# A change to a kernel

A Trainium2 kernel in raw Bass. Each change is traced through the code before it is run; then its result is given, and at the end why.

## The inputs

From the reference program:

~~~python
kernel_name = 'mk_gps_d2_gnn_r32_3c14df'
~~~

The reference program's inputs, by name, type and shape:

~~~text
x: float32 [3125, 256]
src: int32 [50000]
dst: int32 [50000]
L0_gnn_W: float32 [256, 256]
L0_gnn_att_src: float32 [256]
L0_gnn_att_dst: float32 [256]
L0_gnn_bias: float32 [256]
L0_gnn_W_ih: float32 [1024, 256]
L0_gnn_W_hh: float32 [1024, 256]
L0_mix_w_qkv: float32 [256, 768]
L0_mix_b_qkv: float32 [768]
L0_mix_kln_g: float32 [32]
L0_mix_kln_b: float32 [32]
L0_mix_vln_g: float32 [32]
L0_mix_vln_b: float32 [32]
L0_mix_w1: float32 [256, 256]
L0_mix_b1: float32 [256]
L0_mix_w2: float32 [256, 256]
L0_mix_b2: float32 [256]
L0_ffn_gate_w: float32 [256, 8]
L0_ffn_gate_b: float32 [8]
L0_ffn_W1: float32 [8, 256, 512]
L0_ffn_b1: float32 [8, 512]
L0_ffn_W2: float32 [8, 512, 256]
L0_ffn_b2: float32 [8, 256]
L1_gnn_W: float32 [256, 256]
L1_gnn_attn_l: float32 [8, 32]
L1_gnn_attn_r: float32 [8, 32]
L1_mix_Wqkv: float32 [256, 768]
L1_mix_Wproj: float32 [256, 256]
L1_mix_bproj: float32 [256]
L1_mix_ln_g: float32 [256]
L1_mix_ln_b: float32 [256]
L1_mix_Wg1: float32 [256, 64]
L1_mix_bg1: float32 [64]
L1_mix_Wg2: float32 [64, 256]
L1_mix_bg2: float32 [256]
L1_ffn_Wg: float32 [256, 8]
L1_ffn_bg: float32 [8]
L1_ffn_W1: float32 [8, 256, 512]
L1_ffn_b1: float32 [8, 512]
L1_ffn_W2: float32 [8, 512, 256]
L1_ffn_b2: float32 [8, 256]
~~~

## The kernel

This version passes the check below. Parts that the changes do not touch are left out, as marked.

~~~python
from contextlib import ExitStack
import concourse.bass as bass
from concourse import mybir
F32 = mybir.dt.float32
BF16 = mybir.dt.bfloat16
I32 = mybir.dt.int32
I16 = mybir.dt.int16
ALU = mybir.AluOpType
ACT = mybir.ActivationFunctionType
AX = mybir.AxisListType
MAX = bass.bass_isa.ReduceOp.max
N, E = 3125, 50000
P, NT = 125, 25
D = 256
KD = D // 128
HEADS, HC = 8, 32
NE, HID = 8, 512
# ... lines 18 to 25 left out
BW = 4
# ... lines 27 to 31 left out
ROWS = 128
NB = (2 * N + NE * (ROWS - 1)) // ROWS
EC = E // P
class Chain:
    def __init__(self, eng, sem, per):
        self.eng, self.sem, self.per = eng, sem, per
        self.base, self.n = 0, 0
    def step(self, t):
        self.base, self.n = t * self.per, 0
    def link(self, ins):
        ins.then_inc(self.sem, 1)
        self.n += 1
        self.eng.wait_ge(self.sem, self.base + self.n)
    def close(self):
        assert self.n == self.per, self.n
class Stage(ExitStack):
    def __init__(self, nc):
        super().__init__()
        self.nc, self.sems = nc, []
    def sem(self, name):
        self.sems.append(self.nc.alloc_semaphore(name))
        return self.sems[-1]
    def __exit__(self, *error):
        super().__exit__(*error)
        if not error[0]:
            self.nc.clear_and_free_semaphores(self.sems)
            self.nc.all_engine_barrier()
class Memory:
    pass
def table_width(H):
    return D + 2 if H == 1 else D + H
def tile_cols(t):
    return bass.ds(t * P, P)
def valid(t):
    return not isinstance(t, int) or 0 <= t < NT
def pipelined(eng, body, lag, slots=2):
    first = 1 + (lag + 1) // 2 if slots == 2 else -(-(lag + 2) // slots)
    for t in range(slots * first):
        body(t, t % slots)
    with eng.Fori(first, NT // slots) as b:
        for u in range(slots):
            body(b * slots + u, u)
    for t in range(NT // slots * slots, NT + lag):
        body(t, t % slots)
def wait_count(eng, sem, value):
    if not isinstance(value, int) or value > 0:
        eng.wait_ge(sem, value)
def row_of(t3, t):
    return t3[:, bass.ds(t, 1), :].rearrange("p a d -> p (a d)")
def by_feature(bank):
    return bank[:, 0:KD * 128].rearrange("p (k n) -> p k n", k=KD)[:, :, 0:P]
# ... lines 83 to 89 left out
    c.link(pool.affine_select(out=m.before[:, :], in_=m.before[:, :], pattern=[[1, P]],
                              compare_op=ALU.is_ge, fill=0.0, base=-1, channel_multiplier=-1))
    c.link(pool.memset(m.headmask[:, :], 1.0))
    hm = m.headmask[:, :].rearrange("p (g c) -> p g c", c=HC)
    c.link(pool.affine_select(out=hm, in_=hm, pattern=[[-HC, 4], [0, HC]], compare_op=ALU.is_ge,
                              fill=0.0, base=0, channel_multiplier=1))
    c.link(pool.affine_select(out=hm, in_=hm, pattern=[[HC, 4], [0, HC]], compare_op=ALU.is_ge,
                              fill=0.0, base=HC - 1, channel_multiplier=-1))
# ... lines 98 to 103 left out
def edge_tables(nc, m, src, dst, x, w):
    C = 5
    SPLIT = 14
    with Stage(nc) as c:
        def sb(n, s, d=F32):
            return c.enter_context(nc.sbuf_tensor(n, s, d))
        def sem(n):
            return c.sem(n)
# ... lines 112 to 117 left out
        first = sb("edge_first", [128, NT + 1])
# ... lines 119 to 134 left out
        half = sb("edge_half", [P, NT])
        bits = sb("edge_bits", [P, NT], I32)
        other = sb("edge_other", [P, NT])
        shifted = sb("edge_shifted", [P, NT])
        loaded, chain, counted, summed = sem("edge_loaded"), sem("edge_chain"), sem("edge_counted"), sem("edge_summed")
        joined, stored, setup, tabled, turned = sem("edge_joined"), sem("edge_stored"), sem("edge_setup"), sem("edge_tabled"), sem("edge_turned")
        rows_set, last_set = sem("edge_rows_set"), sem("edge_last_set")
        node_in, flipped, node_kept, meaned, counts_out, const_set = [
            sem("edge_" + n) for n in ("node_in", "flipped", "node_kept", "meaned", "counts_out", "const_set")]
        ident_set, bias_set, ones_set, signed = [sem("edge_" + n) for n in ("ident_set", "bias_set", "ones_set", "signed")]
        x_in = [sem(f"edge_x_in{i}") for i in range(NT // C)]
        x_rows = x.rearrange("(t p) d -> p t d", p=P)
        with nc.Block() as block:
# ... lines 148 to 160 left out
            def _(sp):
# ... lines 162 to 170 left out
                sp.dma_start(m.edges[E:E + PAD, :].rearrange("(p c) x -> p c x", p=128), pad[:, :, :]).then_inc(stored, 16)
                sp.wait_ge(stored, 48)
            @block.gpsimd
            def _(pool):
                pool.memset(next_first[:, :], N).then_inc(last_set, 1)
# ... lines 176 to 185 left out
            def _(v):
# ... lines 187 to 198 left out
                v.memset(cnt[:, 0:1], 0.0).then_inc(counted, 1)
# ... lines 200 to 203 left out
                v.tensor_scalar(cnt[:, SPLIT:NT + 1], cnt[:, SPLIT:NT + 1], -0.5, 0.5 * EC, ALU.mult, ALU.add).then_inc(counted, 1)
                for b in range(KD):
                    v.wait_ge(flipped, b + 1)
                    v.tensor_copy(m.nodew[:, b, :], m.bank[2 + b][:, 0:D + 2]).then_inc(node_kept, 1)
                for i in range(NT // C):
                    v.wait_ge(x_in[i], 32)
                    for t in range(i * C, (i + 1) * C):
# ... lines 211 to 217 stand in the diff
                k.link(v.tensor_copy(unordered[:, :], m.bank[0][0:1, 64:66]))
                v.wait_ge(setup, 4)
                k.link(v.tensor_copy(start_i[:, :], first[:, 0:NT]))
                k.link(v.tensor_scalar(start_i[:, :], start_i[:, :], 9, None, ALU.arith_shift_right))
                k.link(v.tensor_copy(start[:, :], start_i[:, :]))
# ... lines 223 to 234 left out
                v.wait_ge(turned, 1)
                v.tensor_copy(m.steps[:, :, :].rearrange("o x g -> o (x g)"), m.bank[1][0:1, 0:512]).then_inc(rows_set, 1)
            @block.tensor
            def _(pe):
# ... lines 239 to 247 left out
                pe.wait_ge(ones_set, 1)
                pe.wait_ge(counted, 2)
# ... lines 250 to 254 left out
                ins.then_inc(turned, 1)
        order_edges(nc, m, c, unordered, pairs, dstf, first)
def order_edges(nc, m, c, unordered, pairs, dstf, first):
    def sb(n, s, d=F32):
        return c.enter_context(nc.sbuf_tensor("order_" + n, s, d))
# ... lines 260 to 267 left out
    low_set, chain, owned, ranked, placed, moved, gone, go = [
        c.sem("order_" + n) for n in ("low_set", "chain", "owned", "ranked", "placed", "moved", "gone", "go")]
    def flags(eng):
        _, r = nc.values_load_multi_w_load_instructions(unordered[0:1, 0:2], engines=[eng.engine], min_val=0, max_val=P)
        return r[0] + r[1]
    with nc.Block() as block:
# ... lines 274 to 287 left out
        def _(v):
            with v.If(flags(v) > 0):
                k = Chain(v, chain, 8)
                v.wait_ge(low_set, 1)
                v.tensor_copy(front[:, :], first[0:P, 0:NT]).then_inc(low_set, 1)
                v.wait_ge(low_set, 2)
                with v.Fori(0, EC) as i:
                    k.step(i)
                    k.link(v.tensor_scalar(reached[:, :], low[:, :], dstf[:, bass.ds(i, 1)], None, ALU.is_le))
# ... lines 297 to 305 left out
                    k.link(v.tensor_copy(pair[:, :], pairs[:, bass.ds(i, 1), :].rearrange("p a x -> p (a x)")))
                    v.sem_inc(placed, 1)
                    k.close()
        @block.tensor
        def _(pe):
            with pe.If(flags(pe) > 0):
                with pe.Fori(0, EC) as i:
# ... lines 313 to 320 stand in the diff
    k.link(v.tensor_scalar(half, half, 0.5, None, ALU.mult))
    k.link(v.tensor_tensor(half, half, half, ALU.mult))
    k.link(v.tensor_tensor(other, stats[:, :, 2], stats[:, :, 5], ALU.add))
    k.link(v.scalar_tensor_tensor(var, other, 1.0 / D, half, ALU.mult, ALU.add))
def normalise(nc, m, tag):
    with Stage(nc) as c:
        half, other, shifted = [c.enter_context(nc.sbuf_tensor(tag + n, [P, NT], F32)) for n in ("_half", "_other", "_shifted")]
        bits = c.enter_context(nc.sbuf_tensor(tag + "_bits", [P, NT], I32))
        meaned, rooted = c.sem(tag + "_meaned"), c.sem(tag + "_rooted")
# ... lines 330 to 336 stand in the diff
        return c.enter_context(nc.sbuf_tensor(n, s, F32))
    m.nodew = sb("w0_node", [128, KD, D + 2])
    m.gatew = sb("w0_gates", [128, KD, 3 * D])
    m.gbias = sb("w0_gbias", [P, D])
# ... lines 341 to 359 left out
    for x, n in enumerate(("g", "b")):
        for h in range(4):
            jobs.append((m.kgb[h * HC:(h + 1) * HC, x:x + 1], w["L0_mix_kln_" + n].rearrange("(c o) -> c o", o=1)))
        jobs.append((m.vgb[:, x, :].rearrange("p (h c) -> p h c", c=HC),
                     w["L0_mix_vln_" + n].rearrange("(o c) -> o c", o=1).to_broadcast([4, HC]).partition_broadcast(128)))
    return jobs + [(m.w1[:, :, :], w["L0_mix_w1"].rearrange("(k p) d -> p k d", p=128)),
                   (m.w2[:, :, :], w["L0_mix_w2"].rearrange("(k p) d -> p k d", p=128)),
                   (m.b1[:, :], w["L0_mix_b1"].rearrange("(k p) -> p k", p=128)),
                   (m.b2[:, :], w["L0_mix_b2"].partition_broadcast(P)),
                   (gn[:, 0:2, :], w["L0_gnn_W_ih"][0:D, :].rearrange("(k p) d -> p k d", p=128)),
# ... lines 370 to 502 stand in the diff
    LOAD = 8
    LATE = 4
    with Stage(nc) as c:
        def sb(n, s, d=F32):
            return c.enter_context(nc.sbuf_tensor(tag + n, s, d))
        def sem(n):
            return c.sem(tag + n)
        rows = sb("_rows", [128, R, BW, W])
# ... lines 511 to 515 left out
        if H == 1:
            wts = sb("_wts", [128, 2, BW, 1])
            won = sb("_won", [128, 2, BW, P])
            ident = sb("_ident", [128, 128], BF16)
# ... lines 520 to 527 left out
        landed, freed, split, split_chain, marked, turned, kept, scored, zchain, zed, exped, weighed, summed, added = [
            sem(n) for n in ("_landed", "_freed", "_split", "_split_chain", "_marked", "_turned", "_kept", "_scored", "_zchain", "_zed",
# ... lines 530 to 540 left out
        def valid(p):
            return 0 <= p < STEPS
        def column(eng, kind, top):
            held = {}
            def of(i):
                lo = i // LOAD * LOAD
# ... lines 547 to 554 left out
        with nc.Block() as block:
            @block.sync
            def _(sp):
                done = summed if H == 1 else weighed
                last_of = column(sp, DONE, STEPS)
                for q in range(NBLK):
                    last = last_of(q - LATE) if 0 <= q - LATE < NBLK - R else None
                    sp.wait_ge(gathered[q % R], (q // R + 1) * (16 * BW))
                    sp.sem_inc(landed, 1)
                    if last is not None:
                        sp.wait_ge(done, last)
                        sp.sem_inc(freed, 1)
            @block.gpsimd
            def _(pool):
                for q in range(NBLK):
                    if q == R:
                        bounds.gpsimd(pool)
                    if q >= R:
                        pool.wait_ge(freed, q - R + 1)
                    for w in range(BW):
                        at = (q * BW + w) * 2
                        pool.indirect_dma_start(rows[:, q % R, w, :], None, m.table[H],
                                                bass.IndirectOffsetOnAxis(ap=m.eall[:, at:at + 1], axis=0)).then_inc(gathered[q % R], 16)
# ... lines 578 to 676 left out
                def add(p):
                    v.wait_ge(summed, p + 1)
                    v.wait_ge(own_in, min(p + 1, NT))
                    if p > 0:
                        v.wait_ge(added, p)
                    acc = row_of(m.acc[:, :, 0:W], tile_of(p))
                    v.tensor_tensor(acc, acc, sum_banks[p % 2][0:P, 0:W], ALU.add).then_inc(added, 1)
# ... lines 684 to 729 left out
        def sb(n, s):
            return c.enter_context(nc.sbuf_tensor("cell_" + n, s, F32))
        def sem(n):
            return c.sem("cell_" + n)
# ... lines 734 to 740 left out
        inv, agged, tanhed, turned, kept, gated, acted = sem("inv"), sem("agged"), sem("tanhed"), sem("turned"), sem("kept"), sem("gated"), sem("acted")
# ... lines 742 to 807 left out
def experts(nc, m, tag, gw, gb, W1, b1, W2, b2, weighted, jobs, out):
    B, C = 5, 5
    NC = 2 * NT
    SX, SW, SY = 4, 4, 4
    normalise(nc, m, tag + "_ln")
    with Stage(nc) as c:
        def sb(n, s, d=F32):
            return c.enter_context(nc.sbuf_tensor(tag + n, s, d))
        def sem(n):
            return c.sem(tag + n)
        gws = sb("_gws", [128, KD, NE])
        gbs = sb("_gbs", [P, NE])
        shift = sb("_shift", [P, NT])
        xst = sb("_xst", [128, 2, KD, P])
# ... lines 822 to 836 left out
        part = sb("_part", [P, NT, NE])
# ... lines 838 to 841 left out
        first = sb("_first", [128, NE])
# ... lines 843 to 847 left out
        lo = sb("_lo", [P, NC])
        hi = sb("_hi", [P, NC])
# ... lines 850 to 873 left out
        def halves(u, x):
            at = (u % 2 * 2 + x) * C
            return w2_rows[0:P, at:at + C, :]
        loaded, w2_in, b2_in, b1_in, jobs_in, rows_stored, out_stored = [
            sem(n) for n in ("_loaded", "_w2_in", "_b2_in", "_b1_in", "_jobs_in", "_rows_stored", "_out_stored")]
        chain, numbered, normed, turned, staged, logged, kept = [
            sem(n) for n in ("_chain", "_numbered", "_normed", "_turned", "_staged", "_logged", "_kept")]
# ... lines 881 to 886 left out
        yy_in = [sem(f"_yy_in{s}") for s in range(2)]
        flipped, flat, hidden, bent, made, summed, halved, used = [
# ... lines 889 to 896 left out
        with nc.Block() as block:
            @block.sync
            def _(sp):
# ... lines 900 to 904 left out
                for i in range(0, NT, C):
                    sp.wait_ge(normed, i + C)
                    copy_rows(sp, m.xrows.rearrange("(t p) d -> p t d", p=P)[:, i:i + C, :], m.acc[:, i:i + C, 0:D], rows_stored)
# ... lines 908 to 910 left out
                for j in range(NB):
                    s = j % SW
                    if s == 0:
                        e = experts_of(sp, j, SW)
                    if j >= SW:
                        sp.wait_ge(bent, j - SW + 1)
                    sp.dma_start(w1[:, s, :, :], W1[bass.ds(e[s], 1), :, :].rearrange("a (k p) h -> p (a k) h", p=128)).then_inc(w_in[s], 16)
# ... lines 918 to 930 stand in the diff
                    sp.wait_ge(used, NT)
                    copy_rows(sp, out.rearrange("(t p) d -> p t d", p=P)[:, NT - C:NT, :], m.xs[:, NT - C:NT, :], out_stored)
                    sp.wait_ge(out_stored, 32 * (NT // C))
            @block.gpsimd
            def _(pool):
# ... lines 936 to 945 left out
                pool.iota(spare[:, :], pattern=[[ROWS, NB]], base=2 * N + 1, channel_multiplier=1,
                          allow_small_or_imprecise_dtypes=True).then_inc(numbered, 1)
                pool.memset(zero[:, :], 0.0).then_inc(numbered, 1)
                def gather(j):
                    if j >= SX:
                        pool.wait_ge(flipped, j - SX + 1)
                    pool.indirect_dma_start(xb[:, j % SX, :], None, m.xrows,
                                            bass.IndirectOffsetOnAxis(ap=src_i[:, j:j + 1], axis=0)).then_inc(x_in[j % SX], 16)
# ... lines 954 to 966 left out
            def _(pe):
                def turn(t):
                    pe.wait_ge(normed, t + 1)
                    if t >= 2:
                        pe.wait_ge(staged, t - 1)
                    for k in range(KD):
                        ins = pe.transpose(m.bank[t % 2][:, k * 128:k * 128 + P], m.acc[:, t, k * 128:(k + 1) * 128], m.ident[0:P, 0:P])
                    ins.then_inc(turned, 1)
# ... lines 975 to 982 left out
                def rank(i):
                    pe.wait_ge(masked, i + 1)
                    at = both[:, i * B:(i + 1) * B, :].rearrange("p t e -> p (t e)")
# ... lines 986 to 1065 left out
            def _(v):
# ... lines 1067 to 1069 left out
                def norm(t):
                    v.tensor_scalar(m.acc[:, t, 0:D], row_of(m.xs, t), m.rstd[:, t:t + 1], shift[:, t:t + 1],
                                    ALU.mult, ALU.add).then_inc(normed, 1)
# ... lines 1073 to 1140 left out
                for g in range(NC // C):
                    s = g % 2
                    at = slice(g * C, (g + 1) * C)
# ... lines 1144 to 1149 left out
                    v.tensor_tensor(hot_lo[:, s, :, :], lane[:, :].unsqueeze(1).to_broadcast([P, C, 128]),
                                    lo[:, at].unsqueeze(2).to_broadcast([P, C, 128]), ALU.is_equal).then_inc(hot, 1)
# ... lines 1152 to 1172 left out
                def finish(j, e):
                    v.wait_ge(made, j + 1)
                    if j >= SY:
                        v.wait_ge(y_out[j % SY], 16 * (j // SY))
                    v.tensor_tensor(y[:, j % SY, :], out_banks[j % 2][:, 0:D], b2s[:, bass.ds(e, 1), :].rearrange("p a d -> p (a d)"),
                                    ALU.add).then_inc(summed, 1)
                v.wait_ge(b2_in, 16)
                for j in range(NB + 2):
                    if j < NB:
                        lay(j)
                    if j >= 2:
# ... lines 1184 to 1214 stand in the diff
    m.lngT = sb("w1_lng", [128, KD])
    m.lnbT = sb("w1_lnb", [128, KD])
    al = m.al = sb("w1_attn", [128, 2, D])
    jobs = [(m.nodew[:, :, 0:D], w["L1_gnn_W"].rearrange("(k p) d -> p k d", p=128)),
            (al[:, 0, :], w["L1_gnn_attn_l"].rearrange("h c -> (h c)").partition_broadcast(128)),
            (al[:, 1, :], w["L1_gnn_attn_r"].rearrange("h c -> (h c)").partition_broadcast(128)),
# ... lines 1221 to 1247 stand in the diff
    W = D + 2
    C = 5
    with Stage(nc) as c:
        def sb(n, s):
            return c.enter_context(nc.sbuf_tensor("nt0_" + n, s, F32))
        def sem(n):
            return c.sem("nt0_" + n)
        shift = sb("shift", [P, NT])
        xn = sb("xn", [P, 4, D])
        chain, normed, added, turned, staged, rowed, row_kept, moved, ones_set, stored, edges_in = [
            sem(n) for n in ("chain", "normed", "added", "turned", "staged", "rowed", "row_kept", "moved", "ones_set", "stored", "edges_in")]
        table = m.table[1].rearrange("(t p) w -> p t w", p=P)
        with nc.Block() as block:
            @block.vector
            def _(v):
                v.scalar_tensor_tensor(shift[:, :], m.mean[:, :], -1.0, m.rstd[:, :], ALU.mult, ALU.mult).then_inc(chain, 1)
                v.wait_ge(chain, 1)
                def give(i):
                    v.wait_ge(row_kept, (i + 1) * C)
                    v.tensor_copy(m.adm[:, i * C:(i + 1) * C, 0:1], m.acc[:, i * C:(i + 1) * C, D + 1:D + 2]).then_inc(moved, 1)
                    v.wait_ge(moved, i + 1)
                    v.memset(m.acc[:, i * C:(i + 1) * C, D + 1:D + 2], 1.0).then_inc(ones_set, 1)
                for t in range(NT):
                    if t >= 4:
                        v.wait_ge(turned, t - 3)
                        v.wait_ge(added, t - 3)
                    v.tensor_scalar(xn[:, t % 4, :], m.xs[:, t, :], m.rstd[:, t:t + 1], shift[:, t:t + 1],
                                    ALU.mult, ALU.add).then_inc(normed, 1)
                    if t >= C and t % C == 4:
                        give(t // C - 1)
                    if t >= 1:
                        v.wait_ge(normed, t)
                        v.tensor_tensor(m.xs[:, t - 1, :], m.xs[:, t - 1, :], xn[:, (t - 1) % 4, :], ALU.add).then_inc(added, 1)
                v.wait_ge(normed, NT)
                v.tensor_tensor(m.xs[:, NT - 1, :], m.xs[:, NT - 1, :], xn[:, (NT - 1) % 4, :], ALU.add).then_inc(added, 1)
# ... lines 1283 to 1286 left out
            def _(a):
                for t in range(NT + 2):
                    if t < NT:
                        a.wait_ge(turned, t + 1)
                        a.activation(m.xT[:, :, tile_cols(t)], by_feature(m.bank[t % 2]), ACT.Copy).then_inc(staged, 1)
                    if t >= 2:
                        a.wait_ge(rowed, t - 1)
                        a.activation(m.acc[:, t - 2, 0:W], m.bank[2 + t % 2][0:P, 0:W], ACT.Copy).then_inc(row_kept, 1)
# ... lines 1295 to 1313 left out
            def _(sp):
                sp.dma_start(m.eall[:, :].rearrange("p (q x) -> p q x", x=2 * BW),
                             m.edges[0:NBLK * BLOCK, :].rearrange("(q p w) x -> p q (w x)", p=128, w=BW)).then_inc(edges_in, 16)
                for to, of in jobs:
                    sp.dma_start(to, of).then_inc(jobs_in, 16)
                for i in range(NT // C):
                    sp.wait_ge(ones_set, i + 1)
                    copy_rows(sp, table[:, i * C:(i + 1) * C, :], m.acc[:, i * C:(i + 1) * C, 0:table_width(1)], stored)
                sp.wait_ge(stored, 32 * (NT // C))
class Mix0:
    G = 2 * HEADS
    NUM, DEN = 9, 5
    B = 5
    KV = 8
    W = 129
    KEYS = 4
# ... lines 1330 to 1333 left out
    def __init__(self, nc, m, c, weights_in, loads):
        def sb(n, s, d=F32):
            return c.enter_context(nc.sbuf_tensor("mix0_" + n, s, d))
# ... lines 1337 to 1339 left out
        self.var = sb("var", [P, 2, self.B, self.G])
        self.rs = sb("rs", [P, 2, self.B, self.G])
        self.bits = sb("bits", [P, self.B, self.G], I32)
        self.part = sb("part", [P, self.B, self.G])
# ... lines 1344 to 1362 left out
        first = self.KEYS + (self.B - 1) * self.NUM // self.DEN + 5
# ... lines 1364 to 1369 left out
        m, kv, W = self.m, self.kv, self.W
# ... lines 1371 to 1469 left out
        for late, lo, hi in ((22, 0, self.BENT), (34, self.BENT, NT)):
# ... lines 1471 to 1547 left out
        var, rs, part = self.var[:, b % 2, :, :], self.rs[:, b % 2, :, :], self.part[:, :, :]
# ... lines 1549 to 1563 left out
        gain, shift = [m.vgb[:, x, :].unsqueeze(1).to_broadcast([128, KD, 128]) for x in range(2)]
# ... lines 1565 to 1576 left out
class Mix1:
    KEYS = 2
# ... lines 1579 to 1582 left out
    B = 5
    def __init__(self, nc, m, c):
        def sb(n, s, d=F32):
            return c.enter_context(nc.sbuf_tensor("mix1_" + n, s, d))
# ... lines 1587 to 1592 left out
        self.part = sb("part", [128, KD, NT])
        self.den = sb("den", [128, KD])
        self.zeros = sb("zeros", [P, 128])
        self.bias = sb("bias", [128, KD])
# ... lines 1597 to 1735 left out
        def sb(n, s):
            return c.enter_context(nc.sbuf_tensor("fin1_" + n, s, F32))
        def sem(n):
            return c.sem("fin1_" + n)
        rden = sb("rden", [P, NT, HEADS])
        e = sb("e", [P, 4, D])
        chain, inverted, scaled, lowered, exped, lifted, added = [
            sem(n) for n in ("chain", "inverted", "scaled", "lowered", "exped", "lifted", "added")]
        with nc.Block() as block:
            @block.gpsimd
            def _(pool):
                pool.wait_ge(inverted, 1)
                for t in range(NT):
                    o = m.acc[:, t, 0:D].rearrange("p (h c) -> p h c", c=HC)
                    pool.tensor_tensor(o, o, rden[:, t, :].unsqueeze(2).to_broadcast([P, HEADS, HC]), ALU.mult).then_inc(scaled, 1)
            @block.scalar
            def _(a):
                for t in range(NT + 1):
                    if t < NT:
                        a.wait_ge(scaled, t + 1)
                        if t >= 4:
                            a.wait_ge(lifted, t - 3)
                        a.activation(e[:, t % 4, :], m.acc[:, t, 0:D], ACT.Relu, scale=-1.0).then_inc(lowered, 1)
                    if t >= 1:
                        a.wait_ge(lowered, t)
                        a.activation(e[:, (t - 1) % 4, :], e[:, (t - 1) % 4, :], ACT.Exp, scale=-1.0).then_inc(exped, 1)
# ... lines 1762 to 1776 left out
def copy_rows(eng, to, of, sem):
    eng.dma_start(to[0:112], of[0:112]).then_inc(sem, 16)
    eng.dma_start(to[112:P], of[112:P]).then_inc(sem, 16)
def root_of(v, k, root, shifted, var, bits, part):
    k.link(v.tensor_scalar(shifted, var, EPS, None, ALU.add))
    k.link(v.tensor_scalar(bits, shifted.bitcast(I32), 1, None, ALU.arith_shift_right))
    k.link(v.tensor_scalar(root.bitcast(I32), bits, -1.0, float(0x5F3759DF), ALU.mult, ALU.add))
    for _ in range(3):
        k.link(v.scalar_tensor_tensor(part, shifted, -0.5, root, ALU.mult, ALU.mult))
        k.link(v.tensor_tensor(part, part, root, ALU.mult))
        k.link(v.scalar_tensor_tensor(root, part, 1.5, root, ALU.add, ALU.mult))
class Bounds:
    def __init__(self, nc, m, c, tag, H, rooms):
        def sb(n, s, d=F32):
            return c.enter_context(nc.sbuf_tensor(tag + "_b" + n, s, d))
        def sem(n):
            return c.sem(tag + "_b" + n)
# ... lines 1794 to 1799 left out
        W = table_width(H)
        self.nc, self.m, self.H = nc, m, H
# ... lines 1802 to 1819 left out
            sem(n) for n in ("_chain", "_ended", "_crossed", "_toped", "_spreaded", "_far_set", "_link_up", "_hot", "_turned", "_fetched",
                             "_widened", "_spread", "_bound", "_go")]
    def flag(self, eng):
        _, r = self.nc.values_load_multi_w_load_instructions(self.far[0:1, 0:1], engines=[eng.engine], min_val=0, max_val=1)
# ... lines 1824 to 1835 left out
        m, H, one, wide = self.m, self.H, self.one, self.wide
# ... lines 1837 to 1853 left out
        nc, m, H = self.nc, self.m, self.H
# ... lines 1855 to 1876 left out
        nc, m, H = self.nc, self.m, self.H
# ... lines 1878 to 1915 left out
def program(nc, w, out):
    m = Memory()
    m.edges = nc.dram_tensor("edge_list", [E + PAD, 2], I32).ap()
    m.table = {H: nc.dram_tensor(f"table{H}", [N, table_width(H)], F32).ap() for H in (1, HEADS)}
    m.xrows = nc.dram_tensor("xrows", [N, D], F32).ap()
    m.yrows = nc.dram_tensor("yrows", [2 * N + NB * ROWS, D], F32).ap()
    with ExitStack() as c:
        c.enter_context(nc.allow_non_contiguous_dma(reason="biases of a few hundred elements, one per partition"))
        def sb(n, s, d=F32):
            return c.enter_context(nc.sbuf_tensor(n, s, d))
        m.bank = [c.enter_context(nc.psum_tensor(f"bank{i}", [128, 512], F32)) for i in range(8)]
        m.ident = sb("ident", [128, 128])
        m.ones = sb("ones", [128, 128])
        m.before = sb("before", [P, P])
# ... lines 1930 to 1932 left out
        m.xs = sb("xs", [P, NT, D])
        m.xT = sb("xT", [128, KD, N])
        m.acc = sb("acc", [P, NT, D + HEADS])
        m.adm = sb("adm", [P, NT, 2 * HEADS])
        m.mean = sb("mean", [P, NT])
        m.rstd = sb("rstd", [P, NT])
        m.var = sb("var", [P, NT])
        m.stats = sb("stats", [P, NT, 6])
        m.steps = sb("steps", [1, 4, 128], I32)
        m.kv = sb("kv", [128, KD, 128])
        m.cw = sb("cw", [P, 2, NT])
        m.btab = sb("btab", [1, NB], I32)
        m.eall = sb("eall", [128, NBLK * BW * 2], I32)
        with ExitStack() as layer:
            jobs = weights0(nc, m, layer, w)
            weights_in = nc.alloc_semaphore("weights0_in")
            edge_tables(nc, m, w["src"], w["dst"], w["x"], w)
            node_tables0(nc, m, jobs, weights_in)
            edge_sums(nc, m, "es0", 1, lambda c: Mix0(nc, m, c, weights_in, 16 * len(jobs)))
            graph_attention0(nc, m)
        with ExitStack() as layer:
# ... lines 1954 to 1965 stand in the diff
                w["L1_ffn_W2"], w["L1_ffn_b2"], False, [], out)
_INS = ["x", "src", "dst", "L0_gnn_W", "L0_gnn_att_src", "L0_gnn_att_dst", "L0_gnn_bias", "L0_gnn_W_ih",
        "L0_mix_w_qkv", "L0_mix_b_qkv", "L0_mix_kln_g", "L0_mix_kln_b", "L0_mix_vln_g", "L0_mix_vln_b",
        "L0_mix_w1", "L0_mix_b1", "L0_mix_w2", "L0_mix_b2", "L0_ffn_gate_w", "L0_ffn_gate_b", "L0_ffn_W1",
        "L0_ffn_b1", "L0_ffn_W2", "L0_ffn_b2", "L1_gnn_W", "L1_gnn_attn_l", "L1_gnn_attn_r", "L1_mix_Wqkv",
        "L1_mix_Wproj", "L1_mix_bproj", "L1_mix_ln_g", "L1_mix_ln_b", "L1_mix_Wg1", "L1_mix_bg1",
# ... lines 1972 to 1986 left out
~~~

## The check

Each version is built for the chip and then run in the instruction-level simulator with its race detector on. The run must end, and the outputs must be finite and agree with the reference within bounds. A version can fail by a data race, a semaphore race, a deadlock, NaN or inf, wrong values, a read of memory that it has not written, or a refusal by the build. The simulator fills memory that was never written with NaN and refuses most reads of bytes that still belong to an earlier tile.

## Change 1, to the kernel above

~~~diff
--- before.py
+++ after.py
@@ -211,7 +211,7 @@
                         ins = v.bn_stats(m.stats[:, t, :], m.xs[:, t, :])
                 ins.then_inc(counts_out, 1)
                 v.wait_ge(counts_out, 1)
-                moments(v, meaned, m.stats, m.mean[:, :], m.var[:, :], half[:, :], other[:, :])
+                moments(v, Chain(v, meaned, 0), m.stats, m.mean[:, :], m.var[:, :], half[:, :], other[:, :])
                 root_of(v, k, m.rstd[:, :], shifted[:, :], m.var[:, :], bits[:, :], half[:, :])
                 v.wait_ge(summed, 1)
                 k.link(v.tensor_copy(first[:, :], m.bank[0][:, 0:NT + 1]))
@@ -313,8 +313,7 @@
                     pe.wait_ge(owned, i + 1)
                     pe.matmul(m.bank[2][0:P, 0:NT], m.before[:, :], own[:, :], start=True, stop=True)
                     pe.matmul(m.bank[2][:, 64:64 + NT], m.ones[0:P, :], own[:, :], start=True, stop=True).then_inc(ranked, 1)
-def moments(v, chained, stats, mean, var, half, other):
-    k = Chain(v, chained, 0)
+def moments(v, k, stats, mean, var, half, other):
     k.link(v.tensor_tensor(mean, stats[:, :, 1], stats[:, :, 4], ALU.add))
     k.link(v.tensor_tensor(half, stats[:, :, 1], stats[:, :, 4], ALU.subtract))
     k.link(v.tensor_scalar(mean, mean, 0.5, None, ALU.mult))
@@ -330,7 +329,7 @@
         with nc.Block() as block:
             @block.vector
             def _(v):
-                moments(v, meaned, m.stats, m.mean[:, :], m.var[:, :], half[:, :], other[:, :])
+                moments(v, Chain(v, meaned, 0), m.stats, m.mean[:, :], m.var[:, :], half[:, :], other[:, :])
                 root_of(v, Chain(v, rooted, 0), m.rstd[:, :], shifted[:, :], m.var[:, :], bits[:, :], half[:, :])
 def weights0(nc, m, c, w):
     def sb(n, s):
@@ -370,133 +369,6 @@
                    (gn[:, 2:4, :], w["L0_gnn_W_ih"][3 * D:4 * D, :].rearrange("(k p) d -> p k d", p=128)),
                    (gn[:, 4:6, :], w["L0_gnn_W_ih"][2 * D:3 * D, :].rearrange("(k p) d -> p k d", p=128)),
                    (m.gbias[:, :], w["L0_gnn_bias"].partition_broadcast(P))]
-class GateHidden:
-    def __init__(self, nc, m, c):
-        def sb(n, s):
-            return c.enter_context(nc.sbuf_tensor("gate_" + n, s, F32))
-        self.m = m
-        self.rstd2, self.scale3, self.shift3, self.part = [sb(n, [P, NT]) for n in ("rstd2", "scale3", "shift3", "part")]
-        self.bits = c.enter_context(nc.sbuf_tensor("gate_bits", [P, NT], I32))
-        self.x3 = sb("x3", [P, 2, D])
-        self.x3T = sb("x3T", [128, 2, KD, P])
-        (self.chain, self.rows3, self.turned, self.scaled, self.made, self.bent) = [
-            c.sem("gate_" + n) for n in ("chain", "rows3", "turned", "scaled", "made", "bent")]
-    def vector_start(self, v):
-        m, rstd2 = self.m, self.rstd2
-        k = Chain(v, self.chain, 0)
-        k.link(v.tensor_tensor(rstd2[:, :], m.rstd[:, :], m.rstd[:, :], ALU.mult))
-        k.link(v.tensor_tensor(rstd2[:, :], rstd2[:, :], m.var[:, :], ALU.mult))
-        root_of(v, k, self.scale3[:, :], self.shift3[:, :], rstd2[:, :], self.bits[:, :], self.part[:, :])
-        k.link(v.tensor_tensor(self.scale3[:, :], m.rstd[:, :], self.scale3[:, :], ALU.mult))
-        k.link(v.scalar_tensor_tensor(self.shift3[:, :], m.mean[:, :], -1.0, self.scale3[:, :], ALU.mult, ALU.mult))
-    def vector(self, v, t, s):
-        m = self.m
-        if valid(t):
-            wait_count(v, self.turned, t - 1)
-            v.tensor_scalar(self.x3[:, s, :], row_of(m.xs, t), self.scale3[:, bass.ds(t, 1)], self.shift3[:, bass.ds(t, 1)],
-                            ALU.mult, ALU.add).then_inc(self.rows3, 1)
-        if valid(t - 1):
-            v.wait_ge(self.turned, t)
-            wait_count(v, self.made, t - 2)
-            for b in range(KD):
-                ins = v.tensor_scalar(self.x3T[:, 1 - s, b, :], m.bank[5 - s][:, b * 128:b * 128 + P], m.lngT[:, b:b + 1],
-                                      m.lnbT[:, b:b + 1], ALU.mult, ALU.add)
-            ins.then_inc(self.scaled, 1)
-    def tensor(self, pe, t, s):
-        m = self.m
-        if valid(t):
-            pe.wait_ge(self.rows3, t + 1)
-            wait_count(pe, self.scaled, t - 1)
-            for b in range(KD):
-                ins = pe.transpose(m.bank[4 + s][:, b * 128:b * 128 + P], self.x3[:, s, b * 128:(b + 1) * 128], m.ident[0:P, 0:P])
-            ins.then_inc(self.turned, 1)
-        if valid(t - 2):
-            pe.wait_ge(self.scaled, t - 1)
-            wait_count(pe, self.bent, t - 3)
-            for b in range(KD):
-                ins = pe.matmul(m.bank[6 + s][0:D // 4, 0:P], m.wg1[:, b, :], self.x3T[:, s, b, :], start=(b == 0), stop=(b == KD - 1))
-            ins.then_inc(self.made, 1)
-    def scalar(self, a, t, s):
-        m = self.m
-        if valid(t - 3):
-            a.wait_ge(self.made, t - 2)
-            a.activation(m.hgT[:, tile_cols(t - 3)], m.bank[7 - s][0:D // 4, 0:P], ACT.Gelu, bias=m.bg1[:, 0:1]).then_inc(self.bent, 1)
-def node_tables(nc, m, tag, H, with_gate=False):
-    W = D + 2 * H
-    C = 5
-    with Stage(nc) as c:
-        def sb(n, s):
-            return c.enter_context(nc.sbuf_tensor(tag + n, s, F32))
-        def sem(n):
-            return c.sem(tag + n)
-        shift = sb("_shift", [P, NT])
-        xn = sb("_xn", [P, 2, D])
-        xst = sb("_xst", [128, 2, KD, P])
-        chain, normed, added, turned, staged, rowed, row_kept, ones_set, stored = [
-            sem(n) for n in ("_chain", "_normed", "_added", "_turned", "_staged", "_rowed", "_row_kept", "_ones_set", "_stored")]
-        gate = GateHidden(nc, m, c) if with_gate else None
-        with nc.Block() as block:
-            @block.vector
-            def _(v):
-                if with_gate:
-                    gate.vector_start(v)
-                v.scalar_tensor_tensor(shift[:, :], m.mean[:, :], -1.0, m.rstd[:, :], ALU.mult, ALU.mult).then_inc(chain, 1)
-                v.wait_ge(chain, 1)
-                if H == 1:
-                    v.memset(m.acc[:, :, D + 1:D + 2], 1.0).then_inc(ones_set, 1)
-                def body(t, s):
-                    if valid(t):
-                        wait_count(v, turned, t - 1)
-                        v.tensor_scalar(xn[:, s, :], row_of(m.xs, t), m.rstd[:, bass.ds(t, 1)], shift[:, bass.ds(t, 1)],
-                                        ALU.mult, ALU.add).then_inc(normed, 1)
-                    if valid(t - 3):
-                        v.wait_ge(rowed, t - 2)
-                        v.tensor_copy(row_of(m.adm[:, :, 0:H], t - 3), m.bank[3 - s][0:P, D + H:W])
-                        v.tensor_copy(row_of(m.acc[:, :, 0:D + H], t - 3), m.bank[3 - s][0:P, 0:D + H]).then_inc(row_kept, 1)
-                    if valid(t) and not with_gate:
-                        v.wait_ge(normed, t + 1)
-                        x_t = row_of(m.xs, t)
-                        v.tensor_tensor(x_t, x_t, xn[:, s, :], ALU.add).then_inc(added, 1)
-                    if with_gate:
-                        gate.vector(v, t, s)
-                pipelined(v, body, 3)
-            @block.scalar
-            def _(a):
-                def body(t, s):
-                    if valid(t):
-                        a.wait_ge(turned, t + 1)
-                        wait_count(a, rowed, t - 1)
-                        a.activation(xst[:, s, :, :], by_feature(m.bank[s]), ACT.Copy)
-                        a.activation(m.xT[:, :, tile_cols(t)], by_feature(m.bank[s]), ACT.Copy).then_inc(staged, 1)
-                    if with_gate:
-                        gate.scalar(a, t, s)
-                pipelined(a, body, 3 if with_gate else 0)
-            @block.tensor
-            def _(pe):
-                def body(t, s):
-                    if valid(t):
-                        pe.wait_ge(normed, t + 1)
-                        wait_count(pe, staged, t - 1)
-                        for k in range(KD):
-                            ins = pe.transpose(m.bank[s][:, k * 128:k * 128 + P], xn[:, s, k * 128:(k + 1) * 128], m.ident[0:P, 0:P])
-                        ins.then_inc(turned, 1)
-                    if valid(t - 2):
-                        pe.wait_ge(staged, t - 1)
-                        wait_count(pe, row_kept, t - 3)
-                        for k in range(KD):
-                            ins = pe.matmul(m.bank[2 + s][0:P, 0:W], xst[:, s, k, :], m.nodew[:, k, 0:W], start=(k == 0), stop=(k == KD - 1))
-                        ins.then_inc(rowed, 1)
-                    if with_gate:
-                        gate.tensor(pe, t, s)
-                pipelined(pe, body, 2)
-            @block.sync
-            def _(sp):
-                if H == 1:
-                    sp.wait_ge(ones_set, 1)
-                for i in range(0, NT, C):
-                    sp.wait_ge(row_kept, i + C)
-                    copy_rows(sp, m.table[H].rearrange("(t p) w -> p t w", p=P)[:, i:i + C, :], m.acc[:, i:i + C, 0:table_width(H)], stored)
-                sp.wait_ge(stored, 32 * (NT // C))
 def edge_sums(nc, m, tag, H, side_of=None):
     R, O = 8, 4
     W = table_width(H)
@@ -918,13 +790,13 @@
                     sp.dma_start(b1s[:, s, :], b1t[:, bass.ds(e[s], 1), :].rearrange("p a k -> p (a k)")).then_inc(w_in[s], 16)
                 for s in range(SY):
                     sp.wait_ge(y_out[s], 16 * (NB // SY))
-                for i in range(0, NT, C):
+                for i in range(0, NT if out is not None else 0, C):
                     u = i // C
                     if u >= 2:
                         sp.wait_ge(used, i - C)
                     for x in range(2):
                         copy_rows(sp, halves(u, x), m.yrows[x * N:(x + 1) * N, :].rearrange("(t p) d -> p t d", p=P)[:, i:i + C, :], yy_in[u % 2])
-                    if out is not None and u >= 1:
+                    if u >= 1:
                         sp.wait_ge(used, i)
                         copy_rows(sp, out.rearrange("(t p) d -> p t d", p=P)[:, i - C:i, :], m.xs[:, i - C:i, :], out_stored)
                 if out is not None:
@@ -1184,31 +1056,23 @@
                         if (j - 2) % SW == 0:
                             e = experts_of(v, j - 2, SW)
                         finish(j - 2, e[(j - 2) % SW])
-                for i in range(0, NT, C):
+                for i in range(0, NT if out is not None else 0, C):
                     u = i // C
                     v.wait_ge(yy_in[u % 2], 64 * (u // 2 + 1))
                     for t in range(i, i + C):
                         x = row_of(m.xs, t)
                         for h, done in ((0, halved), (1, used)):
-                            part_of = halves(u, h)[:, t - i, :]
-                            if weighted:
-                                v.scalar_tensor_tensor(x, part_of, m.cw[:, h, t:t + 1], x, ALU.mult, ALU.add).then_inc(done, 1)
-                            else:
-                                v.tensor_tensor(x, x, part_of, ALU.add).then_inc(done, 1)
+                            v.tensor_tensor(x, x, halves(u, h)[:, t - i, :], ALU.add).then_inc(done, 1)
                             if h == 0:
                                 v.wait_ge(halved, t + 1)
-                        if out is None:
-                            v.wait_ge(used, t + 1)
-                            v.bn_stats(row_of(m.stats, t), x)
 def weights1(nc, m, c, w):
     def sb(n, s):
         return c.enter_context(nc.sbuf_tensor(n, s, F32))
     GH = D // 4
-    m.nodew = sb("w1_node", [128, KD, D + 2 * HEADS])
+    m.nodew = sb("w1_node", [128, KD, D + 2 * HEADS + GH])
     m.wqkv = sb("w1_qkv", [128, KD, 3 * D])
     m.wproj = sb("w1_proj", [128, KD, D])
     m.bproj = sb("w1_bproj", [P, D])
-    m.wg1 = sb("w1_g1", [128, KD, GH])
     m.wg2 = sb("w1_g2", [GH, D])
     m.bg1 = sb("w1_bg1", [GH, 1])
     m.bg2 = sb("w1_bg2", [128, KD])
@@ -1221,27 +1085,168 @@
             (m.wqkv[:, :, :], w["L1_mix_Wqkv"].rearrange("(k p) d -> p k d", p=128)),
             (m.wproj[:, :, :], w["L1_mix_Wproj"].rearrange("(k p) d -> p k d", p=128)),
             (m.bproj[:, :], w["L1_mix_bproj"].partition_broadcast(P)),
-            (m.wg1[:, :, :], w["L1_mix_Wg1"].rearrange("(k p) d -> p k d", p=128)),
+            (m.nodew[:, :, D + 2 * HEADS:], w["L1_mix_Wg1"].rearrange("(k p) d -> p k d", p=128)),
             (m.wg2[:, :], w["L1_mix_Wg2"]),
             (m.bg1[:, :], w["L1_mix_bg1"].rearrange("(p o) -> p o", o=1)),
             (m.bg2[:, :], w["L1_mix_bg2"].rearrange("(k p) -> p k", p=128)),
             (m.lngT[:, :], w["L1_mix_ln_g"].rearrange("(k p) -> p k", p=128)),
             (m.lnbT[:, :], w["L1_mix_ln_b"].rearrange("(k p) -> p k", p=128))]
     return jobs
-def score_columns1(nc, m):
-    al = m.al
-    with Stage(nc) as c2:
-        pr = c2.enter_context(nc.sbuf_tensor("w1_prod", [128, KD, 2, D], F32))
-        chain = c2.sem("w1_chain")
+def combine_tables1(nc, m):
+    GH = D // 4
+    W = D + 2 * HEADS + GH
+    C = 5
+    ENDS = (10, 18, NT)
+    GROUP = 4
+    groups = [range(i, min(i + GROUP, NT)) for i in range(0, NT, GROUP)]
+    with Stage(nc) as c:
+        def sb(n, s, d=F32):
+            return c.enter_context(nc.sbuf_tensor("ct1_" + n, s, d))
+        def sem(n):
+            return c.sem("ct1_" + n)
+        yy = sb("yy", [P, 2, 2, C, D])
+        pr = sb("pr", [128, KD, 2, D])
+        half, other, shifted, shift, rho = [sb(n, [P, NT]) for n in ("half", "other", "shifted", "shift", "rho")]
+        bits = sb("bits", [P, NT], I32)
+        bias = sb("bias", [GH, 1])
+        xn = sb("xn", [P, 4, D])
+        tail = sb("tail", [P, NT, HEADS + GH])
+        yy_in = [sem(f"yy_in{i}") for i in range(2)]
+        (first, used, counted, chain, normed, turned, staged, rowed, row_kept, stored, biased, scaled, gated, zturned, bent) = [
+            sem(n) for n in ("first", "used", "counted", "chain", "normed", "turned", "staged", "rowed", "row_kept", "stored",
+                             "biased", "scaled", "gated", "zturned", "bent")]
+        table = m.table[HEADS].rearrange("(t p) w -> p t w", p=P)
         with nc.Block() as block:
+            @block.sync
+            def _(sp):
+                def load(u):
+                    for x in range(2):
+                        copy_rows(sp, yy[:, u % 2, x, :, :], m.yrows[x * N:(x + 1) * N, :].rearrange("(t p) d -> p t d", p=P)[:, u * C:(u + 1) * C, :],
+                                  yy_in[u % 2])
+                def store(u):
+                    sp.wait_ge(row_kept, (u + 1) * C)
+                    copy_rows(sp, table[:, u * C:(u + 1) * C, :], m.acc[:, u * C:(u + 1) * C, 0:table_width(HEADS)], stored)
+                load(0)
+                load(1)
+                for u in range(NT // C):
+                    if u + 2 < NT // C:
+                        sp.wait_ge(used, (u + 1) * C)
+                        load(u + 2)
+                    if u >= 2:
+                        store(u - 2)
+                for u in range(NT // C - 2, NT // C):
+                    store(u)
+                sp.wait_ge(stored, 32 * (NT // C))
+            @block.gpsimd
+            def _(pool):
+                for t in range(NT):
+                    u = t // C
+                    if t % C == 0:
+                        pool.wait_ge(yy_in[u % 2], 64 * (u // 2 + 1))
+                    pool.scalar_tensor_tensor(m.xs[:, t, :], yy[:, u % 2, 0, t % C, :], m.cw[:, 0, t:t + 1], m.xs[:, t, :],
+                                              ALU.mult, ALU.add).then_inc(first, 1)
             @block.vector
             def _(v):
                 k = Chain(v, chain, 0)
                 for b in range(KD):
                     for x in range(2):
-                        k.link(v.tensor_tensor(pr[:, b, x, :], m.nodew[:, b, 0:D], al[:, x, :], ALU.mult))
+                        k.link(v.tensor_tensor(pr[:, b, x, :], m.nodew[:, b, 0:D], m.al[:, x, :], ALU.mult))
                         at = D + x * HEADS
                         k.link(v.tensor_reduce(m.nodew[:, b, at:at + HEADS], pr[:, b, x, :].rearrange("p (h c) -> p h c", c=HC), AX.X, ALU.add))
+                v.wait_ge(biased, 1)
+                k.link(v.tensor_tensor(bias[:, :], m.bg1[:, :], m.bank[6][0:GH, 0:1], ALU.add))
+                for b in range(KD):
+                    gate = m.nodew[:, b, D + 2 * HEADS:W]
+                    ins = v.tensor_scalar(gate, gate, m.lngT[:, b:b + 1], None, ALU.mult)
+                ins.then_inc(scaled, 1)
+                def add(t):
+                    u = t // C
+                    if t % C == 0:
+                        v.wait_ge(yy_in[u % 2], 64 * (u // 2 + 1))
+                    v.wait_ge(first, t + 1)
+                    v.scalar_tensor_tensor(m.xs[:, t, :], yy[:, u % 2, 1, t % C, :], m.cw[:, 1, t:t + 1], m.xs[:, t, :],
+                                           ALU.mult, ALU.add).then_inc(used, 1)
+                def stats(t):
+                    v.wait_ge(used, t + 1)
+                    v.bn_stats(m.stats[:, t, :], m.xs[:, t, :]).then_inc(counted, 1)
+                def norms(lo, hi):
+                    at = slice(lo, hi)
+                    v.wait_ge(counted, hi)
+                    moments(v, k, m.stats[:, at, :], m.mean[:, at], m.var[:, at], half[:, at], other[:, at])
+                    root_of(v, k, m.rstd[:, at], shifted[:, at], m.var[:, at], bits[:, at], half[:, at])
+                    k.link(v.scalar_tensor_tensor(shift[:, at], m.mean[:, at], -1.0, m.rstd[:, at], ALU.mult, ALU.mult))
+                def norm(t):
+                    if t >= 4:
+                        v.wait_ge(turned, t - 3)
+                    v.tensor_scalar(xn[:, t % 4, :], m.xs[:, t, :], m.rstd[:, t:t + 1], shift[:, t:t + 1], ALU.mult, ALU.add).then_inc(normed, 1)
+                done, ready = 0, 0
+                for t in range(NT):
+                    add(t)
+                    if t >= 1:
+                        stats(t - 1)
+                    if done < ready:
+                        norm(done)
+                        done += 1
+                    if t + 1 in ENDS:
+                        stats(t)
+                        norms(ready, t + 1)
+                        ready = t + 1
+                while done < NT:
+                    norm(done)
+                    done += 1
+                k.link(v.tensor_tensor(rho[:, :], m.rstd[:, :], m.rstd[:, :], ALU.mult))
+                k.link(v.tensor_tensor(other[:, :], rho[:, :], m.var[:, :], ALU.mult))
+                root_of(v, k, rho[:, :], shifted[:, :], other[:, :], bits[:, :], half[:, :])
+                v.wait_ge(row_kept, NT)
+                v.tensor_copy(m.adm[:, :, 0:HEADS], tail[:, :, 0:HEADS])
+                gates = tail[:, :, HEADS:]
+                v.tensor_tensor(gates, gates, rho[:, :].unsqueeze(2).to_broadcast([P, NT, GH]), ALU.mult).then_inc(gated, 1)
+            @block.scalar
+            def _(a):
+                for t in range(NT + 2):
+                    if t < NT:
+                        a.wait_ge(turned, t + 1)
+                        a.activation(m.xT[:, :, tile_cols(t)], by_feature(m.bank[t % 2]), ACT.Copy).then_inc(staged, 1)
+                    if t >= 2:
+                        row = m.bank[2 + t % 2]
+                        a.wait_ge(rowed, t - 1)
+                        a.activation(m.acc[:, t - 2, 0:D + HEADS], row[0:P, 0:D + HEADS], ACT.Copy)
+                        a.activation(tail[:, t - 2, :], row[0:P, D + HEADS:W], ACT.Copy).then_inc(row_kept, 1)
+                for g, tiles in enumerate(groups):
+                    n = len(tiles) * P
+                    a.wait_ge(zturned, g + 1)
+                    a.activation(m.hgT[:, tiles[0] * P:tiles[0] * P + n], m.bank[4 + g % 2][0:GH, 0:n], ACT.Gelu, bias=bias[:, 0:1]).then_inc(bent, 1)
+            @block.tensor
+            def _(pe):
+                for b in range(KD):
+                    ins = pe.matmul(m.bank[6][0:GH, 0:1], m.nodew[:, b, D + 2 * HEADS:W], m.lnbT[:, b:b + 1], start=(b == 0), stop=(b == KD - 1))
+                ins.then_inc(biased, 1)
+                for t in range(NT + 1):
+                    if t < NT:
+                        pe.wait_ge(normed, t + 1)
+                        if t >= 2:
+                            pe.wait_ge(staged, t - 1)
+                        for b in range(KD):
+                            ins = pe.transpose(m.bank[t % 2][:, b * 128:b * 128 + P], xn[:, t % 4, b * 128:(b + 1) * 128], m.ident[0:P, 0:P])
+                        ins.then_inc(turned, 1)
+                    if t == 1:
+                        pe.wait_ge(scaled, 1)
+                    if t >= 1:
+                        u = t - 1
+                        pe.wait_ge(staged, u + 1)
+                        if u >= 2:
+                            pe.wait_ge(row_kept, u - 1)
+                        for b in range(KD):
+                            ins = pe.matmul(m.bank[2 + u % 2][0:P, 0:W], m.xT[:, b, tile_cols(u)], m.nodew[:, b, 0:W], start=(b == 0), stop=(b == KD - 1))
+                        ins.then_inc(rowed, 1)
+                pe.wait_ge(gated, 1)
+                for g, tiles in enumerate(groups):
+                    if g >= 2:
+                        pe.wait_ge(bent, g - 1)
+                    for t in tiles:
+                        at = (t - tiles[0]) * P
+                        ins = pe.transpose(m.bank[4 + g % 2][0:GH, at:at + P], tail[:, t, HEADS:], m.ident[0:P, 0:P])
+                    ins.then_inc(zturned, 1)
 def due(i, first, num, den, count=NT):
     return [t for t in range(count) if first + t * num // den == i]
 def node_tables0(nc, m, jobs, jobs_in):
@@ -1954,12 +1959,10 @@
             jobs = weights1(nc, m, layer, w)
             experts(nc, m, "ffn0", w["L0_ffn_gate_w"], w["L0_ffn_gate_b"], w["L0_ffn_W1"], w["L0_ffn_b1"],
                     w["L0_ffn_W2"], w["L0_ffn_b2"], True, jobs, None)
-            score_columns1(nc, m)
             m.kT = layer.enter_context(nc.sbuf_tensor("kT", [128, KD, N], F32))
             m.hgT = layer.enter_context(nc.sbuf_tensor("hgT", [D // 4, N], F32))
             m.nmax = layer.enter_context(nc.sbuf_tensor("nmax", [128, KD], F32))
-            normalise(nc, m, "ln1")
-            node_tables(nc, m, "nt1", HEADS, True)
+            combine_tables1(nc, m)
             edge_sums(nc, m, "es1", HEADS, lambda c: Mix1(nc, m, c))
             finish1(nc, m)
         experts(nc, m, "ffn1", w["L1_ffn_Wg"], w["L1_ffn_bg"], w["L1_ffn_W1"], w["L1_ffn_b1"],
~~~

### Trace

1. The hunks, in order.
   - `edge_tables` and `normalise`: `moments` now takes a `Chain` built by the caller.
   - `GateHidden` and `node_tables` are deleted, and their semaphores and waits go with them.
   - `experts`: the final combine runs only when `out is not None`. The weighted combine and its `bn_stats` are gone.
   - `weights1`: `m.nodew` grows to 336 columns per k, `m.wg1` disappears, and the gate job loads into `m.nodew[:, :, 272:]`.
   - `score_columns1` is replaced by `combine_tables1`: SBUF `yy`, `pr`, `xn`, `tail` and small tiles; banks 0 to 6; 17 semaphores; work on all five engines.
   - `program`: the calls to `score_columns1`, `normalise` and `node_tables` give way to `combine_tables1`.

2. `moments(v, Chain(v, meaned, 0), ...)` gives the same per-instruction counts as the old `k = Chain(v, chained, 0)` inside the function. In `combine_tables1` one chain `k` on `chain` goes through both `moments` and `root_of`. `link` waits for `base + n`, and `n` keeps growing in Python with base 0. Every link is a completion wait, so this closes.

3. `experts` with `out=None`: does removing the combine leave a waiter? The SP loop and the DVE loop both become `range(0, 0, C)`. The printed waits on `used`, `halved` and `yy_in` sit inside those loops or under `if out is not None`. SP still runs `sp.wait_ge(y_out[s], 16 * (NB // SY))`, so the stores to `m.yrows` are awaited, and `Stage.__exit__` adds an all-engine barrier. The new reader of `m.yrows` is ordered after them.

4. Columns: W = 256 + 16 + 64 = 336 fp32 = 1344 bytes, inside one 2 KiB bank. Removing `wg1` frees 2·64·4 = 512 bytes per partition and `nodew` gains 512, so the weights are neutral. New stage tiles: `yy` 20480, `pr` 4096, `xn` 4096, `tail` 7200, plus about 600. The large persistent tiles are `kT` 25000, `hgT` 12500, `xs` 25600, `xT` 25000 and `acc` 26400. The printed tiles come to roughly 175 KB, far below 208 KiB.

5. `yy` slots. `load(0)` and `load(1)` each add four DMAs of 16, which is 64. Pool and DVE wait `64 * (u // 2 + 1)`: 64 for u=0 and 1, 128 for u=2 and 3, 192 for u=4. `load(2)` overwrites slot 0 after `used >= 5`. The increment on `used` comes from an `add` that waited `first >= t + 1`, so Pool's reads are finished too. The earlier 64 had been fully awaited before the next load could raise the same semaphore. No mixed count.

6. `m.xs[:, t, :]`: Pool writes it and increments `first`. DVE waits `first >= t + 1`, rewrites it and increments `used`. `stats(t)` waits `used >= t + 1`. The Pool instruction uses a `[P, 1]` scalar and SBUF operands only, so PSUM is not touched. The Trainium skill does not say whether Pool has this exact two-op form, so a small build risk stays open.

7. Start of the weight path. PE's matmul into `bank[6]` reads the raw gate columns and increments `biased`. DVE waits `biased >= 1` before scaling the gate in place. PE waits `scaled >= 1` at t=1 before the first row matmul. The score columns were linked before `scaled`. Both gate scalings run on VectorE's strict FIFO, with the increment on the last. Does the ACT bias read meet a finished `bias`? ACT waits `zturned`, which follows `gated`, which follows the bias link. Closed.

8. PE and ACT banks. Transpose t uses bank t%2. At t=2 it waits `staged >= 1`, at t=24 `staged >= 23`: tile t-2 has been read. Row matmul u uses bank 2+u%2; at u=2 it waits `row_kept >= 1`. ACT reads the same bank parity for tile t-2 after `rowed >= t - 1`. Its `row_kept` increment is on the second of two FIFO reads. PE iteration t needs `staged >= t`, given by ACT iteration t-1, which needs only earlier rows. No cycle. The late transposes fill 4·125 = 500 columns of banks 4/5 with `bent >= g - 1` before reuse.

9. `norm(t)` waits `turned >= t - 3` before reusing `xn[:, t % 4]`. At t=4 it needs `turned >= 1`, which PE gives after `normed >= 1`. No later DVE instruction is needed, so DVE does not deadlock here.

10. Does `counted` number the tiles exactly? The loop runs `if t >= 1: stats(t - 1)`, and also `if t + 1 in ENDS: stats(t)`. For t=1..9 the first form emits stats(0..8), so 9 increments. At t=9, t+1=10 is in `ENDS`, and stats(9) makes 10. `norms(0, 10)` waits `counted >= 10`, which is exact.

11. At t=10 the loop emits `stats(t - 1)` = stats(9) a second time. It writes the same values, and the earlier readers of `m.stats[:, 9, :]` were linked to completion. The value is harmless, but `counted` is now one ahead of the tile number.

12. At t=17: trips 10..17 add eight increments, stats(9..16), bringing the count to 18. Then `stats(17)` issues `v.bn_stats(m.stats[:, 17, :], ...)`, whose completion gives 19. `norms(10, 18)` runs `v.wait_ge(counted, hi)` with hi=18. That is met by the completion of stats(16), before stats(17) is complete. The next instruction is the first link of `moments`, reading `stats[:, :, 1]` and `stats[:, :, 4]` over tiles 10..17, tile 17 included.

13. Does another line order the write of `m.stats[:, 17, :]` before that read? `norm(7)` sits before stats(17), not after it. The wait on `used >= 18` covers add(17) and VectorE's work before it, not stats(17). No link lies between `bn_stats` and the first `tensor_tensor`. The Trainium skill's VectorE page says that the DRAIN does not make a same-engine read-after-write safe and that a consecutive read can see stale data. FIFO issue therefore does not close it.

14. The last group is looser. Trips 18..24 add seven, stats(17..23), to reach 26, and stats(24) gives 27. `norms(18, 25)` waits for 25, so stats(23) as well as stats(24) can be outstanding by semaphore. The same unordered read recurs.

15. End of DVE: `rho`, `other` and `root_of` are linked; `tail` is read after `row_kept >= 25`; `gated` is on the in-place multiply. The copy to `adm` only reads `tail` columns 0..7, disjoint from the gates. SP's stores wait on `row_kept`. Nothing further is found there.

16. Weighing: the duplicated stats at the `ENDS` edges leave `counted` one too high, so the wait at 18 does not cover tile 17's `bn_stats`. The missing ordering is fixed in the code on every schedule and is met before any output exists. Finite wrong statistics would only be its consequence. The Pool instruction form is the lesser, build-time risk. The forecast is a data race on `m.stats`, between `bn_stats` of tile 17 and the first read in `moments`.

Verdict before the run: it fails with a data race (chance of passing: 6 in 100).

### Result

The version was refused by the build.

~~~text
ValueError: I-27647: Engine Pool is invalid for TensorScalarPtr instruction. Must be DVE. A scalar_tensor_tensor runs only on the Vector engine (DVE), and the compiler refuses the program. Use nc.vector.scalar_tensor_tensor
  line 1987, in kernel: program(nc, args, out)
  line 1965, in program: combine_tables1(nc, m)
  line 1140, in combine_tables1: @block.gpsimd
  line 1146, in _: pool.scalar_tensor_tensor(m.xs[:, t, :], yy[:, u % 2, 0, t % C, :], m.cw[:, 0, t:t + 1], m.xs[:, t, :],
~~~

## Trying a fix

Step 6 left this open as a build risk: line 1146, `pool.scalar_tensor_tensor`, is a TensorScalarPtr, refused on Pool with I-27647. Only VectorE may issue it, so `add` takes it over. Steps 10 to 14 found the extra `counted` increments; those duplicate `stats` calls are dropped too.

~~~diff
--- before.py
+++ after.py
@@ -1138,12 +1138,4 @@
                     store(u)
                 sp.wait_ge(stored, 32 * (NT // C))
-            @block.gpsimd
-            def _(pool):
-                for t in range(NT):
-                    u = t // C
-                    if t % C == 0:
-                        pool.wait_ge(yy_in[u % 2], 64 * (u // 2 + 1))
-                    pool.scalar_tensor_tensor(m.xs[:, t, :], yy[:, u % 2, 0, t % C, :], m.cw[:, 0, t:t + 1], m.xs[:, t, :],
-                                              ALU.mult, ALU.add).then_inc(first, 1)
             @block.vector
             def _(v):
@@ -1164,4 +1156,6 @@
                     if t % C == 0:
                         v.wait_ge(yy_in[u % 2], 64 * (u // 2 + 1))
+                    v.scalar_tensor_tensor(m.xs[:, t, :], yy[:, u % 2, 0, t % C, :], m.cw[:, 0, t:t + 1], m.xs[:, t, :],
+                                           ALU.mult, ALU.add).then_inc(first, 1)
                     v.wait_ge(first, t + 1)
                     v.scalar_tensor_tensor(m.xs[:, t, :], yy[:, u % 2, 1, t % C, :], m.cw[:, 1, t:t + 1], m.xs[:, t, :],
@@ -1183,5 +1177,5 @@
                 for t in range(NT):
                     add(t)
-                    if t >= 1:
+                    if t >= 1 and t not in ENDS:
                         stats(t - 1)
                     if done < ready:
~~~

Both weighted adds now run on VectorE, with the wait on `first` between them, and `used` still frees a `yy` slot after both reads. Skipping `stats(t - 1)` at t = 10 and 18 makes `counted` exactly 10, 18 and 25 at the three waits. No semaphore or tile is added. What remains is a fault in the new stage or the left-out lines that the build refusal hid; a pass is likelier. Chance of passing: 80 in 100.

The patched version passed the check.

The run confirms that the patched version builds and passes; it was not run on a chip. The patch cures the fault, since Pool no longer issues the refused form. It gives up Pool's share of the combine and its overlap with VectorE. Two `tensor_tensor` instructions on Pool, a multiply and then an add, were another possible repair. The `counted` hunk was not tested alone, so its need is not proven. "Steps 10 to 14 found the extra": step 10 found an exact count; steps 11 to 14 found the extra.

## Why change 1 failed

Which engine may issue an instruction is settled when the program is built, before any instruction is simulated. The rule comes from the build's message. Before the change the weighted combine in `experts` issued this operation on `v`, so the limit was never met.

For the statistics, a wait for at least a count covers tile t only if the counted increments cannot all come from earlier instructions. The old combine issued one `bn_stats` per tile, and `normalise` read them in a later stage, behind the all-engine barrier of `Stage.__exit__`.

On a chip. The build refuses this version, so no program exists and nothing reaches a chip.

The trace in hindsight. Step 6 held the deciding line. It checked that the operands were in SBUF and left "a small build risk", so the legality of the opcode on the engine was never settled. Every printed `scalar_tensor_tensor` of the kernel before the change sits on `v`, while its printed Pool arithmetic is `tensor_tensor`; that hints at the limit but does not prove it. Step 16 then put this behind the race, although a build refusal is met before anything is simulated.

The second fault, in steps 11 to 14, was counted correctly, but no run met it: the first version was refused, and the patched version drops the repeated stats with `t not in ENDS`, so that stats(17) gives 18 and stats(24) gives 25.

Step 4 gives roughly 175 KB, but its listed tiles add to about 151,000 bytes; the rest was not added up.

To carry over. When a change puts a vector operation on Pool, check that the builder accepts that instruction on that engine before tracing its semaphores: `scalar_tensor_tensor` is refused there, while a `tensor_tensor` multiply with a broadcast operand, as in `finish1`, is accepted.
